# A change to a kernel

A Trainium2 kernel in Tile for eight cores. Each change is traced through the code before it is run; then its result is given, and at the end why.

## The inputs

From the reference program:

~~~python
kernel_name = 'mk_metaformer_d1_conv_nhwc512_r4_15d77f'
_drawn_inputs = setup_float32
def setup_float32(seed: int=0):
    np.random.seed(seed)
    _w = jnp.asarray
    def _rec_inputs():
        import jax
        import jax.numpy as jnp
        _gk = jax.random.key(0)
        x = -0.000125 + 0.9999 * jax.random.normal(jax.random.fold_in(_gk, 1), (16, 16, 16, 128), jnp.float32)
        return x
    x = _rec_inputs()
    def _L0_conv_setup():
        import jax, jax.numpy as jnp
        import numpy as np
        GROUPS = 8
        STRIDES = (1, 1)
        DILATION = (1, 1)
        key = jax.random.key(0)
        k1, k2, k3 = jax.random.split(key, 3)
        inputs = jax.random.normal(k1, (16, 16, 16, 128), dtype=jnp.float32)
        kernel = jax.random.normal(k2, (3, 3, 128 // GROUPS, 128), dtype=jnp.float32) * 0.05
        bias = jax.random.normal(k3, (128,), dtype=jnp.float32) * 0.05
        return {'inputs': inputs, 'kernel': kernel, 'bias': bias}
    _L0_conv_all = _L0_conv_setup()
    _L0_conv_in = {k: v for k, v in _L0_conv_all.items() if k in ('kernel', 'bias')}
    del _L0_conv_all
    def _L0_ffn_setup():
        import jax, jax.numpy as jnp
        import numpy as np
        B, S, D, H, E, K = (2, 512, 128, 256, 8, 2)
        def _moe(x, router_w, w_gate, w_up, w_down):
            bsz, seq, d = x.shape
            flat = x.reshape(-1, d)
            logits = flat @ router_w.T
            topk_vals, topk_idx = jax.lax.top_k(logits, K)
            topk_w = jax.nn.softmax(topk_vals, axis=-1)
            s = flat.shape[0]
            dense_w = jnp.zeros((s, E), dtype=flat.dtype).at[jnp.arange(s)[:, None], topk_idx].add(topk_w)
            g = jnp.einsum('sd,edh->esh', flat, w_gate)
            u = jnp.einsum('sd,edh->esh', flat, w_up)
            y = jnp.einsum('esh,ehd->esd', jax.nn.silu(g) * u, w_down)
            out = jnp.einsum('esd,se->sd', y, dense_w)
            return out.reshape(bsz, seq, d)
        key = jax.random.key(0)
        k1, k2, k3, k4, k5 = jax.random.split(key, 5)
        return {'x': jax.random.normal(k1, (B, S, D), dtype=jnp.float32), 'router_w': jax.random.normal(k2, (E, D), dtype=jnp.float32) * D ** (-0.5), 'w_gate': jax.random.normal(k3, (E, D, H), dtype=jnp.float32) * D ** (-0.5), 'w_up': jax.random.normal(k4, (E, D, H), dtype=jnp.float32) * D ** (-0.5), 'w_down': jax.random.normal(k5, (E, H, D), dtype=jnp.float32) * H ** (-0.5)}
    _L0_ffn_all = _L0_ffn_setup()
    _L0_ffn_in = {k: v for k, v in _L0_ffn_all.items() if k in ('router_w', 'w_gate', 'w_up', 'w_down')}
    del _L0_ffn_all
    return {'x': x, 'L0_conv_kernel': _L0_conv_in['kernel'], 'L0_conv_bias': _L0_conv_in['bias'], 'L0_ffn_router_w': _L0_ffn_in['router_w'], 'L0_ffn_w_gate': _L0_ffn_in['w_gate'], 'L0_ffn_w_up': _L0_ffn_in['w_up'], 'L0_ffn_w_down': _L0_ffn_in['w_down']}
def setup_float32(seed=0):
    import zlib
    import numpy as np
    out = dict(_drawn_inputs(seed))
    spreads = {}
    factors = {}
    for name, (base, spread) in spreads.items():
        noise = np.random.default_rng([zlib.crc32(name.encode()), seed]).standard_normal(out[name].shape)
        drawn = base * np.exp(spread * noise) if base else spread * noise
        out[name] = jnp.asarray(drawn.astype(out[name].dtype))
    for name, factor in factors.items():
        out[name] = (out[name] * factor).astype(out[name].dtype)
    return out
def setup_inputs():
    return {k: jnp.asarray(v).astype(jnp.bfloat16) for k, v in setup_float32(0).items()}
~~~

## The kernel

This version passes the check below.

~~~python
import concourse.bass as bass
from concourse import mybir
from concourse.libnrt import (
    PhysicalAddress,
    get_dma_mask_from_physical,
    logical_to_physical_core_id,
)
BF = mybir.dt.bfloat16
F32 = mybir.dt.float32
ACT = mybir.ActivationFunctionType
ALU = mybir.AluOpType
ENG = mybir.EngineType
NE = 8
NT = 4
NWARM = 10
PRE = (3,)
def input_shard_spec():
    return {"x": (("core_a", "core_b", "hbm"), None, None, None)}
def kernel(tc, ins, outs):
    nc = tc.nc
    x, ck, cb = ins["x"], ins["L0_conv_kernel"], ins["L0_conv_bias"]
    rw, wg, wu, wd = (
        ins["L0_ffn_router_w"],
        ins["L0_ffn_w_gate"],
        ins["L0_ffn_w_up"],
        ins["L0_ffn_w_down"],
    )
    out = outs[0]
    with (
        tc.sbuf_pool(name="const", bufs=1) as const,
        tc.sbuf_pool(name="ffn", bufs=5) as ffn,
        tc.psum_pool(name="pm", bufs=1) as pm,
        tc.psum_pool(name="pg", bufs=2) as pg,
        tc.psum_pool(name="pu", bufs=2) as pu,
        tc.psum_pool(name="po", bufs=2) as po,
        tc.psum_pool(name="pl", bufs=1) as pl,
        tc.manual_schedule(engines={ENG.PE, ENG.DVE, ENG.Activation, ENG.Pool}),
    ):
        recv = [nc.dram_tensor(f"recv{i}", [8, 128, 128], BF) for i in range(NT)]
        res = [const.tile([128, 128], BF, name=f"res{i}") for i in range(NT)]
        kst = const.tile([128, 9, 128], BF, name="kst")
        warm = const.tile([128, 256], BF, name="warm")
        xs = [const.tile([128, 2, 128], BF, name=f"xs{b}") for b in range(2)]
        xv = x.rearrange("b (t h) w c -> b (h w) t c", t=2)
        nc.vector.memset(kst[:, 0:5], 0.0)
        nc.gpsimd.memset(kst[:, 5:9], 0.0)
        nc.vector.memset(warm[:], 0.0)
        nc.sync.dma_start(out=xs[0][:, 0], in_=xv[0][:, 0])
        nc.sync.dma_start(out=xs[0][:, 1], in_=xv[0][:, 1])
        nc.scalar.dma_start(out=kst[0:16], in_=ck.rearrange("kh kw i o -> i (kh kw) o"))
        nc.sync.dma_start(out=xs[1][:], in_=xv[1])
        bias = const.tile([128, 128], BF, name="bias")
        nc.sync.dma_start(out=bias[:], in_=cb[:].partition_broadcast(128))
        rwT = const.tile([128, NE], BF, name="rwT")
        wgs = const.tile([128, NE, 256], BF, name="wgs")
        wus = const.tile([128, NE, 256], BF, name="wus")
        wds = const.tile([128, NE, 2, 128], BF, name="wds")
        wgv, wuv = wg.rearrange("e d h -> d e h"), wu.rearrange("e d h -> d e h")
        wdv = wd.rearrange("e (p c) d -> p e c d", c=2)
        nc.sync.dma_start(out=wgs[:, 0:2], in_=wgv[:, 0:2])
        with nc.allow_non_contiguous_dma("small transposed router load"):
            nc.sync.dma_start(out=rwT[:], in_=rw.rearrange("e d -> d e"))
        nc.sync.dma_start(out=wgs[:, 2:4], in_=wgv[:, 2:4])
        nc.sync.dma_start(out=wus[:, 0:4], in_=wuv[:, 0:4])
        nc.sync.dma_start(out=wds[:, 0:4], in_=wdv[:, 0:4])
        nc.sync.dma_start(out=wgs[:, 4:8], in_=wgv[:, 4:8])
        nc.sync.dma_start(out=wus[:, 4:8], in_=wuv[:, 4:8])
        nc.sync.dma_start(out=wds[:, 4:8], in_=wdv[:, 4:8])
        ident = const.tile([128, 128], BF, name="ident")
        avg = const.tile([128, 128], BF, name="avg")
        zsel = const.tile([128, 240], BF, name="zsel")
        shl = const.tile([128, 8, 16], BF, name="shl")
        shr = const.tile([128, 8, 16], BF, name="shr")
        xpad = [[const.tile([128, 288], BF, name=f"xpad{b}_{kw}") for kw in range(3)] for b in range(2)]
        eps1 = const.tile([128, 1], F32, name="eps1")
        eps2 = const.tile([128, 1], F32, name="eps2")
        scr = const.tile([128, 1], F32, name="scr")
        mhalf = const.tile([128, NT, 1], F32, name="mhalf")
        nc.vector.memset(eps1[:], 1e-6)
        nc.vector.memset(eps2[:], 1e-5)
        nc.vector.memset(mhalf[:], -0.5)
        nc.vector.memset(avg[:], 1.0 / 128)
        for b in range(2):
            for kw in range(3):
                nc.vector.memset(xpad[b][kw][:, 0:16], 0.0)
                nc.vector.memset(xpad[b][kw][:, 272:288], 0.0)
        nc.gpsimd.memset(zsel[:], 0.0)
        nc.gpsimd.affine_select(out=zsel[:], in_=zsel[:], compare_op=ALU.not_equal, fill=1.0,
                                base=112, pattern=[[-1, 240]], channel_multiplier=1)
        nc.gpsimd.memset(ident[:], 0.0)
        nc.gpsimd.affine_select(out=ident[:], in_=ident[:], compare_op=ALU.not_equal, fill=1.0,
                                base=0, pattern=[[-1, 128]], channel_multiplier=1)
        nc.gpsimd.memset(shl[:], 0.0)
        nc.gpsimd.memset(shr[:], 0.0)
        nc.gpsimd.affine_select(out=shl[:, :, 1:16], in_=shl[:, :, 1:16], compare_op=ALU.not_equal, fill=1.0,
                                base=0, pattern=[[-16, 8], [-1, 15]], channel_multiplier=1)
        nc.gpsimd.affine_select(out=shr[:, :, 0:15], in_=shr[:, :, 0:15], compare_op=ALU.not_equal, fill=1.0,
                                base=-1, pattern=[[-16, 8], [-1, 15]], channel_multiplier=1)
        perm = [shl[:].rearrange("p h w -> p (h w)"), ident[:], shr[:].rearrange("p h w -> p (h w)")]
        wps = pg.tile([128, 256], F32, name="wps", tag="pg")
        def warmup(n, cols=256):
            for _ in range(n):
                nc.tensor.matmul(wps[:, 0:cols], lhsT=warm[:, 0:128], rhs=warm[:, 0:cols], start=True, stop=True)
        kbd = const.tile([128, 9, 128], BF, name="kbd")
        def build_kernel():
            pools = [(po, "po"), (po, "po"), (pu, "pu")]
            for r, (pool, tag) in enumerate(pools):
                kps = pool.tile([128, 3, 128], F32, name=f"kps{r}", tag=tag)
                for g in range(8):
                    nc.tensor.matmul(kps[:, :, 16 * g : 16 * g + 16], lhsT=zsel[:, 112 - 16 * g : 240 - 16 * g],
                                     rhs=kst[:, 3 * r : 3 * r + 3, 16 * g : 16 * g + 16], start=True, stop=True)
                nc.scalar.copy(kbd[:, 3 * r : 3 * r + 3], kps[:])
        def small(name, n=1):
            return const.tile([128, n], F32, name=name)
        rs1 = [const.tile([128, 2, 1], F32, name=f"rs1_{b}") for b in range(2)]
        xh = [const.tile([128, 2, 128], BF, name=f"xh{b}") for b in range(2)]
        def ln1_stats(b):
            st = const.tile([128, 2, 6], F32, name=f"st1_{b}")
            mv = const.tile([128, 2, 2], F32, name=f"mv1_{b}")
            sd = const.tile([128, 2, 1], F32, name=f"sd1_{b}")
            for t in range(2):
                nc.vector.bn_stats(out=st[:, t], in_=xs[b][:, t])
            return mv, sd, st
        def ln1_aggr(b, mv, sd, st):
            for t in range(2):
                nc.vector.bn_aggr(out=mv[:, t], in_=st[:, t])
        def ln1_sqrt(mv, sd, st):
            nc.scalar.activation(sd[:], mv[:, :, 1:2], ACT.Sqrt, bias=eps1[:])
        def ln1_norm(b, mv, sd, st, eng):
            rs = rs1[b]
            for t in range(2):
                eng.tensor_scalar(out=xh[b][:, t], in0=xs[b][:, t], scalar1=mv[:, t, 0:1],
                                        scalar2=rs[:, t, 0:1], op0=ALU.subtract, op1=ALU.mult)
        def transposes(b):
            pts = {kw: pool.tile([128, 256], BF, name=f"pt{kw}", tag=tag)
                   for kw, pool, tag in ((1, pm, "pm"), (0, pg, "pg"), (2, pu, "pu"))}
            for kw in (1, 0, 2):
                for t in range(2):
                    nc.tensor.transpose(pts[kw][:, 128 * t : 128 * t + 128], xh[b][:, t], perm[kw])
            return pts
        def xpad_copy(b, pts, kw, copy):
            copy(xpad[b][kw][:, 16:272], pts[kw][:])
        tt = [const.tile([128, 128], F32, name=f"tt{i}") for i in range(NT)]
        th = [const.tile([128, 128], BF, name=f"th{i}") for i in range(NT)]
        thT = [const.tile([128, 128], BF, name=f"thT{i}") for i in range(NT)]
        ths = [const.tile([128, NE, 128], BF, name=f"ths{i}") for i in range(NT)]
        wdg = [const.tile([128, NE, 128], BF, name=f"wdg{i}") for i in range(NT)]
        def conv(i, pool, tag):
            b, t = divmod(i, 2)
            cps = pool.tile([128, 128], F32, name="cps", tag=tag)
            nc.tensor.matmul(cps[:], lhsT=avg[:], rhs=bias[:], start=True, stop=False)
            ks = [(kh, kw) for kw in (1, 0, 2) for kh in range(3)]
            for kh, kw in ks:
                r0 = 8 * t + kh
                nc.tensor.matmul(cps[:], lhsT=xpad[b][kw][:, 16 * r0 : 16 * r0 + 128],
                                 rhs=kbd[:, 3 * kh + kw], start=False, stop=((kh, kw) == ks[-1]))
            return cps
        def residual(i, cps):
            b, t = divmod(i, 2)
            nc.vector.scalar_tensor_tensor(out=tt[i][:], in0=cps[:], scalar=0.0, in1=xs[b][:, t],
                                           op0=ALU.max, op1=ALU.add)
        mv2 = const.tile([128, NT, 2], F32, name="mv2")
        rs2 = const.tile([128, NT, 1], F32, name="rs2")
        def ln2_stats(i):
            st = small(f"st2_{i}", 6)
            nc.vector.bn_stats(out=st[:], in_=tt[i][:])
            return st
        def ln2_aggr(i, st):
            nc.vector.bn_aggr(out=mv2[:, i], in_=st[:])
        def ln2_sqrt(i):
            nc.scalar.activation(rs2[:, i], mv2[:, i, 1:2], ACT.Sqrt, bias=eps2[:])
        def ln2_pow(lo, hi):
            nc.gpsimd.tensor_scalar(out=rs2[:, lo:hi], in0=mv2[:, lo:hi, 1:2], scalar1=1e-5, scalar2=None, op0=ALU.add)
            nc.gpsimd.tensor_tensor(out=rs2[:, lo:hi], in0=rs2[:, lo:hi], in1=mhalf[:, lo:hi], op=ALU.pow)
        def ln2_norm(i, eng):
            eng.tensor_scalar(out=th[i][:], in0=tt[i][:], scalar1=mv2[:, i, 0:1],
                              scalar2=rs2[:, i, 0:1], op0=ALU.subtract, op1=ALU.mult)
        def tok_t(i, copy):
            pt2 = pm.tile([128, 128], BF, name="pt2", tag="pm")
            nc.tensor.transpose(pt2[:], th[i][:], ident[:])
            copy(thT[i][:], pt2[:])
        def logits(i, pool=pl, tag="lg"):
            lg = pool.tile([128, NE], F32, name="lg", tag=tag)
            nc.tensor.matmul(lg[:], lhsT=thT[i][:], rhs=rwT[:], start=True, stop=True)
            return lg
        def route(i, lg):
            top, nsm, mk = small(f"top{i}", 8), small(f"nsm{i}"), small(f"mk{i}", NE)
            nc.vector.max(out=top[:], in_=lg[:])
            nc.vector.tensor_scalar(out=mk[:], in0=lg[:], scalar1=top[:, 1:2], scalar2=0.5,
                                    op0=ALU.is_ge, op1=ALU.mult)
            nc.vector.tensor_scalar(out=nsm[:], in0=top[:, 0:1], scalar1=top[:, 1:2], scalar2=-0.5,
                                    op0=ALU.add, op1=ALU.mult)
            return nsm, mk
        def tanh(i, lg, nsm):
            tz = small(f"tz{i}", NE)
            nc.scalar.activation(tz[:], lg[:], ACT.Tanh, bias=nsm[:])
            return tz
        def weights(i, tz, mk):
            w = const.tile([128, NE], BF, name=f"w{i}")
            nc.vector.scalar_tensor_tensor(out=w[:], in0=tz[:], scalar=1.0, in1=mk[:],
                                           op0=ALU.add, op1=ALU.mult)
            return w
        def diag(i, w, step):
            for e in range(0, NE, step):
                nc.gpsimd.affine_select(
                    out=wdg[i][:, e : e + step], in_=w[:, e : e + step].unsqueeze(2).broadcast_to([128, step, 128]),
                    compare_op=ALU.is_equal, fill=0.0, base=0, pattern=[[0, step], [-1, 128]], channel_multiplier=1)
        def scaled(i, e, n, copy):
            sp = pm.tile([128, 4, 128], F32, name="sp", tag="pm")
            for j in range(n):
                nc.tensor.matmul(sp[:, j], lhsT=th[i][:], rhs=wdg[i][:, e + j], start=True, stop=True)
            copy(ths[i][:, e : e + n], sp[:, 0:n])
        ysb = [const.tile([128, NE, 128], BF, name=f"ysb{i}") for i in range(2)]
        ops, gq, uq, hq, yq = {}, {}, {}, {}, {}
        def gate(s):
            i, p = divmod(s, 4)
            gps = pg.tile([128, 2, 2, 128], F32, name="gps", tag="pg")
            for j in range(2):
                for c in range(2):
                    nc.tensor.matmul(gps[:, j, c], lhsT=wgs[:, 2 * p + j, c::2], rhs=thT[i][:], start=True, stop=True)
            sg = ffn.tile([128, 2, 2, 128], BF, name="sg")
            nc.scalar.activation(sg[:], gps[:], ACT.Silu)
            gq[s] = sg
        def up(s):
            i, p = divmod(s, 4)
            ups = pu.tile([128, 2, 2, 128], F32, name="ups", tag="pu")
            for j in range(2):
                e = 2 * p + j
                rhs = ths[i][:, e] if i in PRE else thT[i][:]
                for c in range(2):
                    nc.tensor.matmul(ups[:, j, c], lhsT=wus[:, e, c::2], rhs=rhs, start=True, stop=True)
            uq[s] = ups
        def hid(s):
            h = ffn.tile([128, 2, 2, 128], BF, name="h")
            nc.vector.tensor_tensor(out=h[:], in0=gq.pop(s)[:], in1=uq.pop(s)[:], op=ALU.mult)
            hq[s] = h
        def down(s, copy=nc.scalar.copy):
            i, p = divmod(s, 4)
            h = hq.pop(s)
            if i not in PRE:
                if p % 2 == 0:
                    yq[p // 2] = po.tile([128, 4, 128], F32, name="yps", tag="po")
                for j in range(2):
                    for c in range(2):
                        nc.tensor.matmul(yq[p // 2][:, 2 * (p % 2) + j], lhsT=h[:, j, c], rhs=wds[:, 2 * p + j, c],
                                         start=(c == 0), stop=(c == 1))
                if p % 2 and copy:
                    copy(ysb[i % 2][:, 2 * p - 2 : 2 * p + 2], yq[p // 2][:])
                return
            if p == 0:
                ops[i] = po.tile([128, 128], F32, name="ops", tag="po")
            for j in range(2):
                for c in range(2):
                    nc.tensor.matmul(ops[i][:], lhsT=h[:, j, c], rhs=wds[:, 2 * p + j, c],
                                     start=(p == 0 and j == 0 and c == 0), stop=(p == 3 and j == 1 and c == 1))
        def combine(i, lo, hi):
            if lo == 0:
                ops[i] = po.tile([128, 128], F32, name="ops", tag="po")
            for e in range(lo, hi):
                nc.tensor.matmul(ops[i][:], lhsT=wdg[i][:, e], rhs=ysb[i % 2][:, e], start=(e == 0), stop=(e == NE - 1))
        def final(i):
            nc.vector.tensor_tensor(out=res[i][:], in0=tt[i][:], in1=ops[i][:], op=ALU.add)
        vcopy, acopy = nc.vector.tensor_copy, nc.scalar.copy
        ov = out.rearrange("(r b) (t h) w c -> (h w) r (b t) c", b=2, t=2)
        od = out.rearrange("(r b) (t h) w c -> r (b t) (h w c)", b=2, t=2)
        def exchange(cc, i):
            for arm in tc.SwitchCoreId([ENG.Pool, ENG.SP], n=128):
                rank = arm.logical % 8
                if rank == 0:
                    if i == 0:
                        cc.wait_entry_barrier(synchronizes=[r[:, :, :] for r in recv])
                    nc.sync.dma_start(out=ov[:, 0, i], in_=res[i][:])
                    inc = sum(
                        get_dma_mask_from_physical(
                            logical_to_physical_core_id(arm.logical + r), arm.pa.phys
                        ).bit_count()
                        for r in range(1, 8)
                    )
                    cc.wait_inc(cc.sems[i], inc, acquire=[recv[i][1:8]])
                    nc.sync.dma_start(out=od[1:8, i], in_=recv[i][1:8].rearrange("r p c -> r (p c)"))
                else:
                    dst = PhysicalAddress.from_phys(
                        logical_to_physical_core_id(arm.logical - rank), node_id=arm.node_id_4
                    )
                    cc.remote_dma(
                        recv[i][rank], res[i][:], remote_sem=cc.sems[i],
                        pid=dst.pnc, routing_id=dst.rid,
                        dma_engine_mask=get_dma_mask_from_physical(arm.pa.phys, dst.phys),
                    )
        with tc.collective(replica_groups=[list(range(8))], shared_outs=[r[:, :, :] for r in recv], sems=NT) as cc:
            warmup(NWARM)
            dve, pool = nc.vector, nc.gpsimd
            n0 = ln1_stats(0)
            ln1_aggr(0, *n0)
            ln1_sqrt(*n0)
            build_kernel()
            nc.vector.reciprocal(rs1[0][:], n0[1][:])
            ln1_norm(0, *n0, dve)
            pt = transposes(0)
            n1 = ln1_stats(1)
            warmup(2, 128)
            xpad_copy(0, pt, 1, vcopy)
            xpad_copy(0, pt, 0, acopy)
            xpad_copy(0, pt, 2, vcopy)
            ln1_aggr(1, *n1)
            ln1_sqrt(*n1)
            c0 = conv(0, po, "po")
            residual(0, c0)
            nc.vector.reciprocal(rs1[1][:], n1[1][:])
            st0 = ln2_stats(0)
            ln2_aggr(0, st0)
            ln2_sqrt(0)
            ln1_norm(1, *n1, dve)
            c1 = conv(1, pl, "lg")
            pt = transposes(1)
            nc.scalar.activation(scr[:], eps1[:], ACT.Silu)
            nc.vector.reciprocal(rs2[:, 0], rs2[:, 0])
            ln2_norm(0, dve)
            xpad_copy(1, pt, 1, vcopy)
            tok_t(0, vcopy)
            xpad_copy(1, pt, 0, acopy)
            xpad_copy(1, pt, 2, vcopy)
            residual(1, c1)
            st1 = ln2_stats(1)
            ln2_aggr(1, st1)
            ln2_pow(1, 2)
            gate(0)
            up(0)
            lgs, rts, tzs, ws = {}, {}, {}, {}
            lgs[0] = logits(0)
            gate(1)
            c2 = conv(2, po, "po")
            up(1)
            hid(0)
            ln2_norm(1, dve)
            residual(2, c2)
            gate(2)
            c3 = conv(3, po, "po")
            tok_t(1, acopy)
            hid(1)
            st2 = ln2_stats(2)
            residual(3, c3)
            ln2_aggr(2, st2)
            ln2_pow(2, 3)
            st3 = ln2_stats(3)
            for s in range(2, 15):
                gate(s + 1)
                if s in (3, 5, 7, 8):
                    i = {3: 0, 5: 1, 7: 2, 8: 3}[s]
                    rts[i] = route(i, lgs[i])
                if s == 4:
                    ln2_norm(2, dve)
                up(s)
                if s in (5, 6):
                    tok_t({5: 2, 6: 3}[s], acopy)
                hid(s)
                if s == 2:
                    ln2_aggr(3, st3)
                    ln2_pow(3, 4)
                    ln2_norm(3, pool)
                if s < 14:
                    down(s - 2)
                if s in (3, 5, 7, 8):
                    i = {3: 0, 5: 1, 7: 2, 8: 3}[s]
                    tzs[i] = tanh(i, lgs[i], rts[i][0])
                    diag(i, weights(i, tzs[i], rts[i][1]), 4)
                if s in (4, 6):
                    i = {4: 1, 6: 2}[s]
                    lgs[i] = logits(i)
                if s == 7:
                    lgs[3] = logits(3, pm, "pm")
                if s in (6, 10, 14):
                    combine({6: 0, 10: 1, 14: 2}[s], 0, 4)
                if s in (10, 11):
                    scaled(3, 4 * s - 40, 4, acopy)
                if s in (7, 11):
                    combine({7: 0, 11: 1}[s], 4, 8)
                if s in (7, 11):
                    final({7: 0, 11: 1}[s])
                if s == 9:
                    exchange(cc, 0)
                if s == 12:
                    exchange(cc, 1)
            up(15)
            combine(2, 4, 8)
            hid(15)
            final(2)
            exchange(cc, 2)
            for s in range(12, 16):
                down(s)
            final(3)
            exchange(cc, 3)
~~~

## The check

Each version is built for the chip and then run in the instruction-level simulator with its race detector on. The run must end, and the outputs must be finite and agree with the reference within bounds. A version can fail by a data race, a semaphore race, a deadlock, NaN or inf, wrong values, a read of memory that it has not written, or a refusal by the build. The simulator fills memory that was never written with NaN and refuses most reads of bytes that still belong to an earlier tile. Tile gives a tile its slot at its first write; tiles of one tag take their slots in the order in which the code first writes them, while other ready work may be reordered; a deadlock over slots is found when the kernel is built.

## Change 1, to the kernel above

~~~diff
--- before.py
+++ after.py
@@ -126,9 +126,9 @@
                 nc.vector.bn_aggr(out=mv[:, t], in_=st[:, t])
         def ln1_sqrt(mv, sd, st):
             nc.scalar.activation(sd[:], mv[:, :, 1:2], ACT.Sqrt, bias=eps1[:])
-        def ln1_norm(b, mv, sd, st, eng):
+        def ln1_norm(b, mv, sd, st, eng, ts=(0, 1)):
             rs = rs1[b]
-            for t in range(2):
+            for t in ts:
                 eng.tensor_scalar(out=xh[b][:, t], in0=xs[b][:, t], scalar1=mv[:, t, 0:1],
                                         scalar2=rs[:, t, 0:1], op0=ALU.subtract, op1=ALU.mult)
         def transposes(b):
@@ -300,91 +300,92 @@
             n1 = ln1_stats(1)
             warmup(2, 128)
             xpad_copy(0, pt, 1, vcopy)
+            ln1_aggr(1, *n1)
             xpad_copy(0, pt, 0, acopy)
+            ln1_sqrt(*n1)
             xpad_copy(0, pt, 2, vcopy)
-            ln1_aggr(1, *n1)
-            ln1_sqrt(*n1)
             c0 = conv(0, po, "po")
+            nc.vector.reciprocal(rs1[1][:], n1[1][:])
+            ln1_norm(1, *n1, dve, (0,))
             residual(0, c0)
-            nc.vector.reciprocal(rs1[1][:], n1[1][:])
+            ln1_norm(1, *n1, dve, (1,))
             st0 = ln2_stats(0)
             ln2_aggr(0, st0)
             ln2_sqrt(0)
-            ln1_norm(1, *n1, dve)
             c1 = conv(1, pl, "lg")
             pt = transposes(1)
+            xpad_copy(1, pt, 1, vcopy)
+            xpad_copy(1, pt, 0, acopy)
+            xpad_copy(1, pt, 2, acopy)
             nc.scalar.activation(scr[:], eps1[:], ACT.Silu)
             nc.vector.reciprocal(rs2[:, 0], rs2[:, 0])
             ln2_norm(0, dve)
-            xpad_copy(1, pt, 1, vcopy)
+            c2 = conv(2, po, "po")
+            residual(1, c1)
             tok_t(0, vcopy)
-            xpad_copy(1, pt, 0, acopy)
-            xpad_copy(1, pt, 2, vcopy)
-            residual(1, c1)
+            c3 = conv(3, po, "po")
             st1 = ln2_stats(1)
+            residual(2, c2)
             ln2_aggr(1, st1)
             ln2_pow(1, 2)
             gate(0)
             up(0)
+            residual(3, c3)
+            st2 = ln2_stats(2)
+            st3 = ln2_stats(3)
+            ln2_aggr(2, st2)
+            ln2_aggr(3, st3)
+            ln2_pow(2, 4)
             lgs, rts, tzs, ws = {}, {}, {}, {}
             lgs[0] = logits(0)
             gate(1)
-            c2 = conv(2, po, "po")
             up(1)
             hid(0)
             ln2_norm(1, dve)
-            residual(2, c2)
             gate(2)
-            c3 = conv(3, po, "po")
             tok_t(1, acopy)
             hid(1)
-            st2 = ln2_stats(2)
-            residual(3, c3)
-            ln2_aggr(2, st2)
-            ln2_pow(2, 3)
-            st3 = ln2_stats(3)
+            ln2_norm(2, pool)
+            ln2_norm(3, pool)
             for s in range(2, 15):
                 gate(s + 1)
-                if s in (3, 5, 7, 8):
-                    i = {3: 0, 5: 1, 7: 2, 8: 3}[s]
+                if s in (3, 5, 6, 8):
+                    i = {3: 0, 5: 1, 6: 2, 8: 3}[s]
                     rts[i] = route(i, lgs[i])
-                if s == 4:
-                    ln2_norm(2, dve)
                 up(s)
-                if s in (5, 6):
-                    tok_t({5: 2, 6: 3}[s], acopy)
+                if s in (4, 5):
+                    tok_t({4: 2, 5: 3}[s], acopy)
                 hid(s)
-                if s == 2:
-                    ln2_aggr(3, st3)
-                    ln2_pow(3, 4)
-                    ln2_norm(3, pool)
-                if s < 14:
+                if s < 12:
                     down(s - 2)
-                if s in (3, 5, 7, 8):
-                    i = {3: 0, 5: 1, 7: 2, 8: 3}[s]
+                if s == 12:
+                    down(10)
+                    combine(2, 0, 4)
+                    down(11)
+                if s in (3, 5, 6, 8):
+                    i = {3: 0, 5: 1, 6: 2, 8: 3}[s]
                     tzs[i] = tanh(i, lgs[i], rts[i][0])
                     diag(i, weights(i, tzs[i], rts[i][1]), 4)
-                if s in (4, 6):
-                    i = {4: 1, 6: 2}[s]
-                    lgs[i] = logits(i)
+                if s == 4:
+                    lgs[1] = logits(1)
+                if s == 5:
+                    lgs[2] = logits(2, pm, "pm")
                 if s == 7:
-                    lgs[3] = logits(3, pm, "pm")
-                if s in (6, 10, 14):
-                    combine({6: 0, 10: 1, 14: 2}[s], 0, 4)
-                if s in (10, 11):
-                    scaled(3, 4 * s - 40, 4, acopy)
-                if s in (7, 11):
-                    combine({7: 0, 11: 1}[s], 4, 8)
-                if s in (7, 11):
-                    final({7: 0, 11: 1}[s])
+                    lgs[3] = logits(3)
+                if s in (6, 10):
+                    combine({6: 0, 10: 1}[s], 0, 4)
+                if s in (9, 10):
+                    scaled(3, 4 * s - 36, 4, acopy)
+                if s in (7, 11, 13):
+                    combine({7: 0, 11: 1, 13: 2}[s], 4, 8)
+                if s in (7, 11, 13):
+                    final({7: 0, 11: 1, 13: 2}[s])
                 if s == 9:
                     exchange(cc, 0)
                 if s == 12:
                     exchange(cc, 1)
             up(15)
-            combine(2, 4, 8)
             hid(15)
-            final(2)
             exchange(cc, 2)
             for s in range(12, 16):
                 down(s)
~~~

### Trace

1. Hunks in order.
- `ln1_norm` gains `ts=(0, 1)`, selecting which halves of `xh[b]` it writes.
- `ln1_aggr(1)` and `ln1_sqrt` move between the `xpad[0]` copies. `reciprocal(rs1[1])` and norm t=0 precede `residual(0)`; norm t=1 follows it.
- All three `xpad[1]` copies come right after `transposes(1)`, with kw=2 now on ACT.
- `conv(2)`/`conv(3)` (tag po) move before `gate(0)`. Residuals and stats 2 and 3 move up, with one `ln2_pow(2, 4)`.
- `ln2_norm(2)` and `(3)` run on Pool before the loop.
- Loop: route/tanh/diag of 2 at s=6; `tok_t` 2, 3 at s=4, 5 (pm); `logits(2)` at s=5 in pm; `logits(3)` at s=7 in pl.
- `down(10)`, `combine(2,0,4)`, `down(11)` at s=12; `scaled` at s=9, 10; `combine(2,4,8)` and `final(2)` at s=13, before the exchange.

2. The call `ln1_norm(1, *n1, dve, (0,))` binds b=1, then mv, sd, st from the three-tuple, then eng and ts. Is `xh[1]` whole before `transposes(1)`? The calls with `(0,)` and `(1,)` both stand above it. `rs1[1]` is written from `n1[1]` (sd), after `ln1_sqrt(*n1)`, which follows `ln1_aggr(1)`. Every read has its earlier writer.

3. LN1 queues. DVE: copy kw=1, aggr, copy kw=2, reciprocal, norm t=0, residual(0). ACT: copy kw=0, sqrt. The reciprocal waits for sqrt; sqrt waits for aggr, which is earlier on DVE. ACT's copy kw=0 needs only transposes already in PE order. `residual(0)` needs `conv(0)`, which needs the three `xpad[0]` copies, all ahead of it. No cycle.

4. The new `xpad_copy(1, pt, 2, acopy)` reads 256 bf16 columns of PSUM and writes SBUF. ScalarE may read PSUM in any dtype (the Trainium skill, PSUM page), and the kw=0 copy has the same form. `conv(2)` is traced after all three copies. Could overwriting `xpad` hurt? `xpad[1]` is separate from `xpad[0]`, which `conv(1)` reads. Its border columns 0:16 and 272:288 were memset at the start.

5. Tag po in the opening, two slots: kps0 A, kps1 B, c0 A, c2 B, c3 A. c2 needs the ACT copy of kps1, long before. c3 needs `residual(0)`, which depends only on `conv(0)`. Could PE block in `conv(3)` while DVE waits for PE? DVE after `ln2_norm(0)`: `residual(1)` (needs conv(1), done earlier on PE), then the `tok_t(0)` copy (its transpose precedes conv(3)), stats 1, `residual(2)` (conv(2) precedes), then `residual(3)` (conv(3) precedes). Each of these DVE demands is for PE work that needs nothing later on DVE.

6. pm in the opening has one slot: pt1 of b=1 is released by the DVE copy before `ln2_norm(0)`. The `tok_t(0)` transpose follows, released by its vcopy, then `tok_t(1)`. pl: c1 is released by `residual(1)`, then `logits(0)` takes it. pg: pt0 of b=1 is freed by the ACT copy before gate(1) could need its slot; the last warmup on wps is earlier in PE order. pu: kps2 A, pt2 b0 B, pt2 b1 A, ups0 B, ups1 A after the ACT copy. `hid(0)` and `hid(1)` stand before `up(2)`.

7. `ln2_pow(2, 4)`: in0 `mv2[:, 2:4, 1:2]`, out `rs2[:, 2:4]`, `mhalf[:, 2:4]` are all [128,2,1] F32 in SBUF. Both aggrs precede it, so nothing unwritten is read. `ln2_norm(2, pool)` reads `tt[2]`, `mv2` and `rs2`, all SBUF, so the ban on PSUM for GpSimd is not touched. The skill's GPSIMD page warns about reading partitions another core wrote without a wait; here partition p reads partition p, and Tile tracks the Pool-to-Pool write and read of `rs2`. `ln2_norm(1, dve)` reads column 1 after `ln2_pow(1, 2)`.

8. pm in the loop. s=4: `tok_t(2)`, th[2] from Pool. s=5: `tok_t(3)`, then `logits(2, pm, "pm")`, which needs the ACT copy of `tok_t(3)`; ACT's only earlier work at s=5 is silu of gate(6), already in PE order. `lgs[2]` is read by route and tanh at s=6. The next pm writer is `scaled` at s=9. The one slot is free then.

9. pl in the loop: `lgs[0]` read at s=3; `lgs[1]` written s=4, read s=5; `lgs[3]` written s=7, read s=8. Inside each s, `route` precedes the `logits` call, but it reads a value made in an earlier trip: keys 0, 1, 2, 3 exist before s=3, 5, 6, 8. `gate(8)` at s=7 reads `thT[2]` from s=4, and `gate(12)` at s=11 reads `thT[3]` from s=5.

10. `scaled`: 4·9−36=0 and 4·10−36=4, covering experts 0..7. `wdg[3]` comes from diag at s=8. First reader `up(12)` at s=12. Each sp is 4·128·4 = 2048 bytes, one bank; the second waits for the first's ACT copy, which waits only on PE work already issued.

11. Downs: s=2..11 give 0..9, s=12 gives 10 and 11, the tail gives 12..15: sixteen, none twice. h in ffn has five slots: at s=12 h10, h11, h12 are live; at the tail h12..h15, four. No shortage.

12. po in the loop. s=2 yps A, s=4 yps B, s=6 yps A plus ops[0] B (B freed by the copy in down(3) at s=5), final(0) at s=7. s=8 yps, copied s=9. s=10 yps X, ops[1] Y. s=11: down(9) copies X, final(1) frees Y. s=12: down(10) takes one, `combine(2,0,4)` takes the other, both freed by s=11 work; down(11) completes yps and ACT copies it. s=13: combine(2,4,8), final(2). Tail: ops[3] finds a free slot.

13. Does interleaving down(11) inside the open ops[2] group clear its bits? A first matmul clears bits only in its own bank × quadrants (skill, PSUM page); yps and ops[2] are two live tiles in different banks. In yps each j region finishes its c=0, c=1 pair before the next start.

14. `ysb[0]` for i=2: columns 0:4 written in down(9) at s=11, 4:8 in down(11) at s=12. Reads are at s=12 and s=13. The older readers, combine(0), ran at s=6 and 7. `ysb[1]`: written s=7 and 9, read s=10 and 11. `wdg[2]` from s=6 precedes s=12.

15. Exchange: `res[0]` at s=7, `res[1]` at s=11, `res[2]` at s=13, `res[3]` at the tail, each before its exchange. Does a Pool wait in rank 0 hold up later compute? The last Pool compute is diag(3) at s=8, before exchange(0) at s=9. Semaphore indices and increments are untouched, one per i. The internals of `wait_inc` are not printed.

16. Weighing: arithmetic is unchanged apart from Pool computing norm 2. The riskiest new access is ops[2] opened at s=12 while yps is live; `final(1)` and the down(9) copy at s=11 close it. Next is `lgs[2]` in the single pm slot, closed by its reads at s=6 before `scaled` at s=9. No fault is found, so a pass is forecast.

Verdict before the run: it passes the check (chance of passing: 91 in 100).

### Result

The version passed the check.

## Why change 1 passed

A near version deadlocked:

~~~text
concourse.bass_interp.DeadlockException: Deadlock detected!
Tile pt2_553 (needed by I-554, InstMatmult from kernel.py::180) is waiting for a slot of tag 'pm' of pool 'pm' (bufs=1); all of that tag's slots are held by lg_533.
If the tiles on a line above must be live at the same time, raise bufs= for their tag or give some of them another tag.
Core 0, ins I-555, InstTensorCopy from kernel.py::181 deadlocked waiting for instruction I-554, InstMatmult from kernel.py::180 to complete in instruction I-555
Core 0, ins I-559, InstMatmult from kernel.py::245 deadlocked waiting for instruction I-554, InstMatmult from kernel.py::180 to start in instruction I-559
[cut]
~~~

From that version to this one:

~~~diff
--- before.py
+++ after.py
@@ -354,6 +354,6 @@
                     rts[i] = route(i, lgs[i])
                 up(s)
-                if s in (4, 6):
-                    tok_t({4: 2, 6: 3}[s], acopy)
+                if s in (4, 5):
+                    tok_t({4: 2, 5: 3}[s], acopy)
                 hid(s)
                 if s < 12:
~~~

The tightest place is the single slot of tag `pm` (bufs=1), because the change puts `lgs[2] = logits(2, pm, "pm")` there at s=5. That tile is held until its last reader, `tanh(2)` on ScalarE at s=6.

In the near version `tok_t(3)` ran at s=6, and its ACT copy is written before that tanh. The transpose needed the slot, which the message says was "held by lg_533". The copy I-555 waited for the transpose I-554. The tanh that would free the slot stood behind the copy on ScalarE, whose order `manual_schedule` fixes. That last link is read from the code and is likely; the printed message names the slot holder and I-555's wait, but not the tanh. I-559, a matmul, waited for I-554 to start.

In this version `tok_t({4: 2, 5: 3}[s], acopy)` writes and releases `pt2` at s=5, before `logits(2)` is called in the same trip. No `pm` tile is first written between `logits(2)` and `scaled` at s=9, by which time route and tanh of i=2 have been written.

The rule comes from the message and the code: where `manual_schedule` fixes the order, a new tile of a one-slot tag must not precede, on a queue its own release depends on, the last reader of the old tile.

The trace in hindsight. The forecast was right. Step 8 decided it: it placed `tok_t(3)` before `logits(2)`, with both reads of `lgs[2]` at s=6 and the next `pm` writer at s=9. It did not say that a `tok_t` between `logits(2)` and `tanh(2)` would close a cycle through ScalarE, and step 16 ranked this slot second to `ops[2]`. Step 15 left `wait_inc` internals open; by the settled facts it executes nothing by default and holds no engine, so a Pool stall there was no risk. The pass shows that the h and po slots of steps 11 and 12 suffice; it does not confirm each count in them. Chip behaviour: not run.

To carry over. When a tile moves into a one-slot PSUM tag in a manually scheduled kernel, list its readers on every engine and check that no new tile of that tag, nor the copy that drains it, is written before the last of them on the same queue.
